# A change to a kernel

A Trainium2 kernel in Tile. Each change is traced through the code before it is run; then its result is given, and at the end why.

## The inputs

From the reference program:

~~~python
kernel_name = 'mk_conv_preact_d4_conv_nhwc128_8b66a7'
~~~

The reference program's inputs, by name, type and shape:

~~~text
x: float32 [4, 128, 128, 128]
L0_conv_w_off: float32 [72, 128]
L0_conv_b_off: float32 [72]
L0_conv_w_def: float32 [128, 128, 3, 3]
L1_conv_W: float32 [9, 128, 128]
L2_conv_Wself: float32 [128, 128]
L2_conv_Wm: float32 [128, 128]
L2_conv_Wk: float32 [128, 128]
L3_conv_norm_g: float32 [128]
L3_conv_norm_b: float32 [128]
L3_conv_left_w: float32 [128, 128]
L3_conv_left_b: float32 [128]
L3_conv_right_w: float32 [128, 128]
L3_conv_right_b: float32 [128]
L3_conv_lgate_w: float32 [128, 128]
L3_conv_lgate_b: float32 [128]
L3_conv_rgate_w: float32 [128, 128]
L3_conv_rgate_b: float32 [128]
L3_conv_ogate_w: float32 [128, 128]
L3_conv_ogate_b: float32 [128]
L3_conv_onorm_g: float32 [128]
L3_conv_onorm_b: float32 [128]
L3_conv_to_out_w: float32 [128, 128]
L3_conv_to_out_b: float32 [128]
~~~

## The kernel

This version passes the check below. Parts that the changes do not touch are left out, as marked.

~~~python
from contextlib import ExitStack
from itertools import chain
import concourse.bass as bass
import concourse.tile as tile
from concourse import mybir
from concourse.masks import make_identity
from concourse._compat import with_exitstack
F32 = mybir.dt.float32
I32 = mybir.dt.int32
BF16 = mybir.dt.bfloat16
AF = mybir.ActivationFunctionType
ALU = mybir.AluOpType
# ... lines 13 to 15 left out
P = 128
B = 4
S = 128
NG = 4
NK = 9
NL = NK * NG
CG = P // NG
GS = 4
NGN = P // GS
PADW = S + 2
# ... lines 26 to 31 left out
RY, RX = 3, 4
SY, SX = RY + 2, RX + 2
NS = SY * SX
LG = 32
LANES = LG * NG
CH = 8
NXB = S // RX
NG_X = NXB // 4
NYB = S // RY + 1
NSPLIT = 3
NPART = 2 * NSPLIT
KROWS = NPART * NG + 1
NLY = 2 * 3 * NG
OW = PADW + 2
# ... lines 46 to 77 left out
def gn_free(nc, c, work, keep, psum, stats, tag):
# ... lines 79 to 90 left out
    wide = work.tile([P, 2, NGN, GS], F32, name="gf_wide")
    nc.vector.tensor_copy(wide[:, 0], mcol.unsqueeze(2).to_broadcast([P, NGN, GS]))
    nc.vector.tensor_copy(wide[:, 1], d.unsqueeze(2).to_broadcast([P, NGN, GS]))
    col = psum.tile([P, 2], F32, name="gn_ps2", tag="gn_ps")
    for i in range(2):
        nc.tensor.matmul(
            col[:, i : i + 1], lhsT=wide[:, i].rearrange("p g r -> p (g r)"),
# ... lines 98 to 102 left out
def gn_part(nc, c, work, keep, psum, stats, tag, at="gn_ps"):
# ... lines 104 to 112 left out
    var_ps = psum.tile([P, 1], F32, name="gn_ps4", tag=at)
    nc.tensor.matmul(var_ps, lhsT=c.gmean, rhs=d, start=True, stop=True)
    var = work.tile([P, 1], F32, name="gp_var")
    nc.vector.tensor_copy(var, var_ps)
    return (mean, *scale_shift(nc, c, keep, mean, var, tag))
def gn_steps(nc, c, work, keep, psum, stats, tag, got):
    n = stats.shape[2]
    mv = work.tile([P, NGN, 2], F32, name="gf_mv")
    for g in range(NGN):
        nc.vector.bn_aggr(mv[:, g, :], stats[:, g, :, :].rearrange("p n s -> p (n s)", n=n))
        if g % 8 == 7:
            yield
    mean_bc = psum.tile([P, NGN], F32, name="gn_ps", tag="gn_ps")
    mcol = work.tile([P, NGN], F32, name="gf_mcol")
    nc.vector.tensor_copy(mcol, mv[:, :, 0])
    yield
    nc.tensor.matmul(mean_bc, lhsT=c.mean, rhs=mcol, start=True, stop=True)
    yield
    d = work.tile([P, NGN], F32, name="gf_d")
    nc.vector.tensor_tensor(d, mcol, mean_bc, ALU.subtract)
    nc.vector.tensor_tensor(d, d, d, ALU.mult)
    nc.vector.tensor_tensor(d, d, mv[:, :, 1], ALU.add)
    wide = work.tile([P, 2, NGN, GS], F32, name="gf_wide")
    nc.vector.tensor_copy(wide[:, 0], mcol.unsqueeze(2).to_broadcast([P, NGN, GS]))
    nc.vector.tensor_copy(wide[:, 1], d.unsqueeze(2).to_broadcast([P, NGN, GS]))
    yield
    col = psum.tile([P, 2], F32, name="gn_ps2", tag="gn_ps")
    for i in range(2):
        nc.tensor.matmul(
            col[:, i : i + 1], lhsT=wide[:, i].rearrange("p g r -> p (g r)"),
            rhs=c.mean[:, 0:1], start=True, stop=True,
        )
    yield
    mvp = work.tile([P, 2], F32, name="gf_mvp")
    nc.vector.tensor_copy(mvp, col)
    yield
    got.extend(scale_shift(nc, c, keep, mvp[:, 0:1], mvp[:, 1:2], tag))
    yield
def deform_layer(tc, c, small, x, w_off, b_off, w_def, x1, tabs, offs, offys):
# ... lines 152 to 158 stand in the diff
        ps_t = ctx.enter_context(tc.tile_pool(name="l0ps_t", bufs=1, space=PSUM))
        ps_v = ctx.enter_context(tc.tile_pool(name="l0ps_v", bufs=2, space=PSUM))
        ps_c = ctx.enter_context(tc.tile_pool(name="l0ps_c", bufs=1, space=PSUM))
        NPY, NPX = RY + 1, RX
        NPH = NPY + NPX
        KS = 3
        keep = ctx.enter_context(tc.tile_pool(name="l0keep", bufs=2))
        one = ctx.enter_context(tc.tile_pool(name="l0one", bufs=1))
        two = ctx.enter_context(tc.tile_pool(name="l0two", bufs=2))
        three = ctx.enter_context(tc.tile_pool(name="l0three", bufs=3))
        woff = wp.tile([P, 2 * NL], F32, name="woff")
        boff = wp.tile([2 * NL, 1], F32, name="boff")
        wdef = wp.tile([P, NK, P], F32, name="wdef")
        wsum = wp.tile([2 * NL, 1], F32, name="wsum")
        ranges = wp.tile([2 * NL, 2, B * S // RO], F32, name="ranges")
        spread = wp.tile([P, NPH, LANES], BF16, name="spread")
        lane_y = wp.tile([LANES, RY], F32, name="lane_y")
        places = [wp.tile([P, KS, RY, OW], BF16, name=f"places_{i}") for i in range(3)]
        wide = wp.tile([2 * NL, RO, OW + 2], F32, name="offwide")
# ... lines 178 to 213 stand in the diff
                    "p g (y x) -> p g y x", x=SX
                )
            downi = one.tile([1, RY, LANES], I32, name="downi", tag="rows")
            nc.gpsimd.memset(downi, 0)
            for i in range(RY):
                nc.gpsimd.iota(
                    lanes(downi[:, i]), pattern=[[0, NG], [-1, SY], [0, SX]], base=1 + i,
                    channel_multiplier=0,
                )
            down = one.tile([1, RY, LANES], F32, name="down", tag="rest")
            nc.gpsimd.tensor_copy(down, downi)
            awayi = two.tile([NG, NPH, LANES], I32, name="awayi", tag="x1c")
            nc.gpsimd.memset(awayi, 64)
            for i in range(NPY):
                nc.gpsimd.iota(
                    lanes(awayi[:, i]), pattern=[[0, NG], [1, SY], [0, SX]], base=-1 - i,
                    channel_multiplier=0,
                )
            for i in range(NPX):
                nc.gpsimd.iota(
                    lanes(awayi[:, NPY + i]), pattern=[[0, NG], [0, SY], [1, SX]], base=-1 - i,
                    channel_multiplier=0,
                )
            away = two.tile([NG, NPH, LANES], F32, name="away", tag="x1c")
            nc.gpsimd.tensor_copy(away, awayi)
            nc.gpsimd.affine_select(
                out=away, in_=away, pattern=[[0, NPH], [1, LANES]], compare_op=ALU.is_ge,
                fill=64.0, base=0, channel_multiplier=-LG,
            )
            nc.gpsimd.affine_select(
                out=away, in_=away, pattern=[[0, NPH], [-1, LANES]], compare_op=ALU.is_ge,
                fill=64.0, base=NS - 1, channel_multiplier=LG,
            )
            picks = one.tile([NG, 3, 4, 32], F32, name="picks", tag="rows")
            for i, sign in enumerate((1.0, -1.0, -1.0)):
                nc.gpsimd.memset(picks[:, i], sign)
            for i in range(2):
                first = 1 + NSPLIT * i
                nc.gpsimd.affine_select(
                    out=picks[:, i], in_=picks[:, i], pattern=[[0, 4], [1, 32]],
                    compare_op=ALU.is_ge, fill=0.0, base=-first, channel_multiplier=-NPART,
                )
                nc.gpsimd.affine_select(
                    out=picks[:, i], in_=picks[:, i], pattern=[[0, 4], [-1, 32]],
                    compare_op=ALU.is_ge, fill=0.0, base=first + NSPLIT - 1,
                    channel_multiplier=NPART,
                )
            nc.gpsimd.affine_select(
                out=picks[:, 2], in_=picks[:, 2], pattern=[[0, 4], [-1, 32]],
                compare_op=ALU.is_ge, fill=0.0, base=0, channel_multiplier=0,
# ... lines 264 to 270 stand in the diff
            for i in range(RY):
                nc.tensor.matmul(
                    lane_ps[:, i : i + 1], lhsT=down[:, i], rhs=c.ones[0:1, 0:1],
                    start=True, stop=True,
                )
            nc.vector.tensor_copy(lane_y, lane_ps)
            picks16 = one.tile([NG, 3, P], BF16, name="picks16", tag="ve")
            nc.vector.tensor_copy(picks16, picks.rearrange("g k q r -> g k (q r)"))
            kinds = three.tile([NG, 3, NPH * LANES], BF16, name="kinds", tag="v")
            flat = away.rearrange("g i l -> g (i l)")
            nc.vector.tensor_scalar(kinds[:, 2], flat, 0.0, None, ALU.is_equal)
            nc.vector.scalar_tensor_tensor(
                kinds[:, 0], flat, -1.0, kinds[:, 2], ALU.is_equal, ALU.subtract
            )
            nc.vector.scalar_tensor_tensor(
                kinds[:, 1], flat, 1.0, kinds[:, 0], ALU.is_equal, ALU.add
            )
            nc.vector.tensor_tensor(kinds[:, 1], kinds[:, 1], kinds[:, 2], ALU.subtract)
            to = spread.rearrange("p i l -> p (i l)")
            n = NPH * LANES // 2
            tp = ps_t.tile([P, KS + 1, 512], F32, name="t_ps")
            for h in range(2):
                at = slice(h * n, (h + 1) * n)
                for i in range(3):
                    nc.tensor.matmul(
                        tp[:, h, 0:n], lhsT=picks16[:, i], rhs=kinds[:, i, at],
                        start=i == 0, stop=i == 2,
                    )
                nc.scalar.copy(to[:, at], tp[:, h, 0:n])
            wsum_ps = ps_g.tile([2 * NL, 1], F32, name="wsum_ps", tag="gn_ps")
            nc.tensor.matmul(wsum_ps, lhsT=woff, rhs=c.ones[:, 0:1], start=True, stop=True)
            nc.vector.tensor_copy(wsum, wsum_ps)
            yield
        scales = {}
        def counted(b, dense):
            stats = one.tile([P, NGN, S // RC, 6], F32, name="stats0")
            for r in range(S // RC):
                if dense:
                    xc = three.tile([P, RC, S], F32, name="xc", tag="v")
                else:
                    xc = one.tile([P, RC, S], F32, name="xin")
# ... lines 312 to 317 stand in the diff
                        yield
            if not dense:
                look_ahead(b)
            got = []
            yield from gn_steps(nc, c, one, keep, ps_g, stats, "x", got)
            _, s, t = got
            across = ps_g.tile([2 * NL, 2, P], F32, name="st_ps", tag="gn_ps")
            for i, v in enumerate((s, t)):
                diag = one.tile([P, P], F32, name=f"diag_{i}")
                nc.vector.tensor_scalar(diag, c.ident, v, None, ALU.mult)
                nc.tensor.matmul(
                    across[:, i], lhsT=c.ones[:, 0 : 2 * NL], rhs=diag, start=True, stop=True
                )
            yield
            st = keep.tile([2 * NL, 2, P], F32, name="st")
            nc.vector.tensor_copy(st, across)
            koff = keep.tile([2 * NL, S], F32, name="koff")
            nc.vector.tensor_scalar(koff, st[:, 1], wsum, boff, ALU.mult, ALU.add)
            scales[b] = (s, t, st, koff)
            yield
        def prepared(b, y0):
            table = tabs[b]
            xc = one.tile([P, RC, S], F32, name="xin")
            nc.sync.dma_start(xc, x[b, :, y0 : y0 + RC, :])
            for _ in range(3):
                yield
            s, t, st, koff = scales[b]
            for h in range(0, RC, RO):
                if h % (2 * RO) == 0:
                    rows = one.tile([P, NG, CH, CG], F32, name="rows")
                pt = ps_g.tile([P, RO, P], F32, name="img_ps", tag="gn_ps")
                for i in range(RO):
                    nc.tensor.transpose(pt[:, i], xc[:, h + i, :], c.ident)
                yield
                h0 = h % (2 * RO)
                nc.scalar.activation(
                    rows[:, :, h0 : h0 + RO], pt.rearrange("p r (g c) -> p g r c", g=NG),
                    AF.Identity, bias=t, scale=s,
                )
                if h0:
                    ch = (y0 + h) // CH + 1
                    for q in range(RX):
                        src = rows[q:S:RX].rearrange("x g r c -> x (g r) c")
                        for sx, x0 in ((q + 2, 0), (q - 2, 1)):
                            if sx >= 0:
                                nc.sync.dma_start(
                                    table[ch, :, :, sx, x0 : x0 + NXB, :].rearrange(
                                        "g r x c -> x (g r) c"
                                    ),
                                    src,
                                )
                yield
                yield
                po = ps_g.tile([2 * NL, RO, S], F32, name="off_ps", tag="gn_ps")
                nc.tensor.matmul(po, lhsT=woff, rhs=xc[:, h : h + RO, :], start=True, stop=True)
# ... lines 373 to 378 stand in the diff
                )
                nc.gpsimd.tensor_tensor(
                    off, off, koff.unsqueeze(1).to_broadcast([2 * NL, RO, S]), ALU.add
                )
                yield
                n = (b * S + y0 + h) // RO
                def to(i):
                    return parts[:, i].rearrange("p (r c) -> p r c", c=OW)[:, :, 2 : S + 2]
                def high(t, c0):
                    halves = t.rearrange("p r c -> p (r c)").bitcast(BF16)
                    halves = halves.rearrange("p (r c two) -> p r c two", r=RO, two=2)
                    return halves[:, :, c0 : c0 + S, 1]
                rest = one.tile([2 * NL, RO, S], F32, name="rest")
                nc.scalar.copy(to(0), high(wide, 2))
                nc.gpsimd.tensor_tensor(rest, off, high(wide, 2), ALU.subtract)
                r0 = y0 + h + 2
                for kx in range(KS):
                    nc.sync.dma_start(
                        offys[b][:, r0 : r0 + RO, kx, :],
                        wide[2 * NG * kx : 2 * NG * (kx + 1), :, 2 - kx : 2 - kx + OW],
                    )
                nc.vector.tensor_reduce(ranges[:, 0, n : n + 1], off, AX.XY, ALU.max)
                yield
                nc.vector.tensor_reduce(ranges[:, 1, n : n + 1], off, AX.XY, ALU.min)
                nc.scalar.copy(to(1), high(rest, 0))
                nc.gpsimd.tensor_tensor(to(2), rest, high(rest, 0), ALU.subtract)
                yield
                nc.vector.tensor_scalar(
                    parts[:, NSPLIT:], parts[:, 0:NSPLIT], 0.0, None, ALU.max
                )
                nc.sync.dma_start(
                    offs[b].rearrange("(p n) l -> p n l", n=NPART)[:, :, r0 * OW : (r0 + RO) * OW],
# ... lines 411 to 417 stand in the diff
        def shifted(b, first, ky, row, count):
            whole = offs[b]
            return bass.AP(
                whole.tensor, whole.offset + first * WIDE + (row - ky + 2) * OW + 2,
                [[WIDE, NG * NPART], [NG * NPART * WIDE - 1, KS], [1, count]],
            )
        def same_on_lanes(b, g, row):
            whole = offys[b]
            return bass.AP(
                whole.tensor,
                whole.offset + (g * (S + 4) + row + 2) * KS * OW,
                [[0, LG], [(NG * (S + 4) - 1) * KS * OW, KS - 1], [1, RY * KS * OW]],
            )
        def load_places(b, j):
            t = places[(b * NYB + j) % 3]
            y = tent[(b * NYB + j) % 4]
            from_ = [(X0 + KS * NG * NPART * ky, ky) for ky in range(KS)] + [(0, KS - 1)]
            for q, (first, ky) in enumerate(from_):
                nc.sync.dma_start(
                    y[q * LG : (q + 1) * LG, 0 : KS - 1].rearrange("p i r k c -> p i (r k c)"),
                    same_on_lanes(b, q, RY * j),
                )
                nc.sync.dma_start(
                    t[32 * q + 1 : 32 * q + KROWS].rearrange("p k r c -> p k (r c)"),
                    shifted(b, first, ky, RY * j, RY * OW),
                )
            if j + 1 == NYB:
                for q in (KS - 1, KS):
                    first, ky = from_[q]
                    nc.sync.dma_start(
                        last[32 * q + 1 : 32 * q + KROWS].rearrange("p k r c -> p k (r c)"),
                        shifted(b, first, ky, PADW - 1, OW),
                    )
            return t
        def load_pixels(b, j):
            t = pixels[(b * NYB + j) % 3]
            p = 0
            while p < SY:
                ch, r = divmod(CH - 2 + RY * j + p, CH)
                n = min(SY - p, CH - r)
                for g in range(NG):
                    l0 = g * LG + p * SX
                    nc.sync.dma_start(
                        t[l0 : l0 + n * SX].rearrange("l x c -> l (x c)"),
                        tabs[b][ch, g, r : r + n].rearrange("r s x c -> (r s) (x c)"),
                    )
                p += n
            return t
        def spread_offsets(src, rows, taps):
            tp = ps_t.tile([P, KS + 1, 512], F32, name="t_ps")
            ph0 = 0 if rows == RY else RY
            for i in range(NPX):
                cs = slice(i, OW, RX)
                for q in (*taps, KS):
                    at = slice(32 * q, 32 * q + KROWS)
                    to = tp[0:LANES, q, 0 : rows * OW].rearrange("p (r c) -> p r c", c=OW)
                    if q < KS:
                        nc.tensor.matmul(
                            to[:, :, cs], lhsT=spread[at, NPY + i, :], rhs=src[at, :, cs],
                            start=True, stop=True,
                        )
                    elif i < rows:
                        nc.tensor.matmul(
                            to[:, i], lhsT=spread[at, ph0 + i, :], rhs=src[at, i],
                            start=True, stop=True,
                        )
            return tp
        def across(n, r):
            t = tent[n % 4][:, 0 : KS - 1, r].rearrange("p k x c -> p k (x c)")
            nc.scalar.activation(t, t, AF.Abs, bias=lane_y[:, r : r + 1])
        def lowered(n):
            t = tent[n % 4][:, 0 : KS - 1]
# ... lines 490 to 496 stand in the diff
                nc.vector.tensor_tensor(loaded, loaded, tx[:, 0 : KS - 1], ALU.mult)
            nc.vector.tensor_tensor(
                m, ty[:, 0:n].rearrange("p (r c) -> p r c", c=OW), tx[:, KS - 1], ALU.mult
            )
        def sample(m, pix, i, rows):
            n = rows * RX
            vp = ps_v.tile([P, 4 * n + 2 * rows], F32, name="v_ps")
            for h in range(5 if i + 1 == NG_X else 4):
                xb = 4 * i + h
                w = RX if xb < NXB else 2
                for g in range(NG):
                    at = slice(g * LG, g * LG + NS)
                    nc.tensor.matmul(
                        vp[g * CG : (g + 1) * CG, h * n : h * n + rows * w].rearrange(
                            "p (k c) -> p k c", c=w
                        ),
                        lhsT=pix[at, xb, :], rhs=m[at, :, RX * xb : RX * xb + w],
                        start=True, stop=True,
                    )
            return vp
        def keep_samples(vp, v, i, rows):
            n = rows * RX
            c0 = 4 * RX * i
            nc.scalar.copy(
                v[:, :, c0 : c0 + 4 * RX].rearrange("p k (h c) -> p k h c", c=RX),
                vp[:, 0 : 4 * n].rearrange("p (h k c) -> p k h c", h=4, c=RX),
            )
            if i + 1 == NG_X:
                nc.scalar.copy(
                    v[:, :, S:], vp[:, 4 * n :].rearrange("p (k c) -> p k c", c=2)
                )
        chunk = {}
        to_count = []
        def finish(b, y0, y1, pc, xr, stats):
            y = y0
            while y < y1:
                r = y % RC
                if r == 0:
                    chunk[b] = two.tile([P, RC, S], F32, name="x1c")
                n = min(RC - r, y1 - y)
                nc.vector.scalar_tensor_tensor(
                    chunk[b][:, r : r + n, :], pc[:, y - y0 : y - y0 + n, :], 0.0,
                    xr[:, y - y0 : y - y0 + n, :], ALU.max, ALU.add,
                )
                y += n
                if y % RC == 0:
                    to_count.extend(
                        (stats[:, g, y // RC - 1, :], chunk[b][:, :, g * GS : (g + 1) * GS])
                        for g in range(NGN)
                    )
                    nc.sync.dma_start(x1[b, :, y - RC : y, :], chunk[b])
        def count(n):
            for _ in range(min(n, len(to_count))):
# ... lines 550 to 556 stand in the diff
            for m, ((ky, at, v, k0, r0, r1), kx) in enumerate(todo):
                if m >= first and (m - first) % each == 0:
                    yield
                nc.tensor.matmul(
                    pc[:, at : at + r1 - r0, :], lhsT=wdef[:, 3 * ky + kx, :],
                    rhs=v[:, k0 // KS, r0:r1, kx, kx : kx + S],
                    start=m == 0, stop=m + 1 == len(todo),
                )
            yield
            finish(b, y0, y1, pc, xr, stats)
        def terms_of(j, before, now):
            if j == 0:
                return 0, 1, [(2, 0, now, 6, 2, 3), (1, 0, now, 3, 1, 2), (0, 0, now, 0, 0, 1)]
            return RY * j - 2, RY * j + 1, [
                (0, 0, before, 0, 1, 3), (1, 0, before, 3, 2, 3),
                (0, 2, now, 0, 0, 1), (2, 0, now, 6, 0, 3), (1, 1, now, 3, 0, 2),
            ]
        blocks = [(b, j) for b in range(B) for j in range(NYB)]
        norms = [None] * B
        ready = [0] * B
        given = [0] * B
        beside = {"now": None, "ahead": None, "norms": [], "count": 1, "row": (0, 0)}
        def x1_norm(b, stats):
            got = []
            yield from gn_steps(nc, c, one, small, ps_g, stats, f"x1_{b}", got)
            norms[b] = got[1:]
        def next_job():
            b, row = beside["row"]
            nb = next((i for i in range(b, B) if given[i] < S), B)
            lead = (nb - b) * S + (given[nb] if nb < B else 0) - row
            if beside["count"] <= min(nb, B - 1) or (lead > 20 and beside["count"] == b + 1 < B):
                beside["count"] += 1
                return counted(beside["count"] - 1, False)
            if nb < B:
                given[nb] += RC
                return prepared(nb, given[nb] - RC)
            return None
        def look_ahead(b):
            job = next_job()
            if job is not None:
                next(job)
            beside["ahead"] = job
        def step(b, row):
            beside["row"] = (b, row)
            if beside["now"] is None:
                if beside["norms"]:
                    beside["now"] = beside["norms"].pop(0)
                else:
                    beside["now"] = beside["ahead"] or next_job()
                    beside["ahead"] = None
                if beside["now"] is None:
                    return False
            try:
                next(beside["now"])
            except StopIteration:
                beside["now"] = None
            return True
        def need(b, row):
            while ready[b] <= min(row, S - 1):
                step(b, row)
        rows_in = {}
        def spread_row(n, kx):
            return spread_offsets(rows_in[n][:, kx], RY, range(KS))
        def multiply(n, kx, tp):
            t = tent[n % 4][:, :, :, kx]
            tents(tp, t[:, KS - 1], t[:, 0 : KS - 1], RY)
        def load_row(n):
            if n < len(blocks):
                b, j = blocks[n]
                need(b, RY * j + 3)
                rows_in[n] = load_places(b, j)
        order = {getattr(mybir.EngineType, e) for e in ("PE", "Activation", "DVE", "Pool", "SP")}
        ctx.enter_context(tc.manual_schedule(engines=order))
        nc.scalar.dma_start(woff[:, NLY:], w_off[:, NLY:])
        nc.scalar.dma_start(boff[NLY:], b_off[:, NLY:].rearrange("o n -> n o"))
        for kx in range(KS):
            at = slice(2 * NG * kx, 2 * NG * (kx + 1))
            nc.scalar.dma_start(
                woff[:, at].rearrange("p (i g) -> p i g", g=NG),
                w_off[:, 0:NLY].rearrange("p (i k g) -> p i k g", k=KS, g=NG)[:, :, kx],
            )
            nc.scalar.dma_start(
                boff[at],
                b_off[:, 0:NLY].rearrange("o (i k g) -> i k g o", k=KS, g=NG)[:, kx],
            )
        nc.scalar.dma_start(wdef, w_def)
# ... lines 643 to 649 stand in the diff
            if i == 10:
                next(beside["now"])
        for n in range(3):
            load_row(n)
        pixel_tiles = {n: load_pixels(*blocks[n]) for n in range(2)}
        for n in range(2):
            for r in range(RY):
                across(n, r)
            lowered(n)
        for kx in range(KS):
            multiply(0, kx, spread_row(0, kx))
        vps, before, convs, stats = None, None, iter(()), None
        for n, (b, j) in enumerate(blocks):
            pix = pixel_tiles.pop(n)
            m = tent[n % 4].rearrange("p k r x c -> p (k r x) c")
            more = n + 1 < len(blocks)
            end = j + 1 == NYB
            if end:
                me = one.tile([LANES, KS, 1, OW], F32, name="me")
            v = three.tile([P, KS, RY, KS, PADW], F32, name="v")
            vk = v.rearrange("p k r x c -> p (k r x) c")
            for i in range(NG_X):
                if i == 2:
                    load_row(n + 3)
                    if n + 2 < len(blocks):
                        pixel_tiles[n + 2] = load_pixels(*blocks[n + 2])
                kx = i // 2
                batch = more and i in (0, 2, 4)
                if batch:
                    tp = spread_row(n + 1, kx)
                if vps is not None:
                    keep_samples(*vps)
                if i % 2 == 0:
                    next(convs, None)
                    next(convs, None)
                vps = sample(m, pix, i, NK * RY), vk, i, NK * RY
                if batch:
                    multiply(n + 1, kx, tp)
                if n + 2 < len(blocks) and i > 4:
# ... lines 689 to 691 left out
                if end and i in (3, 5, 7):
                    kx = (i - 3) // 2
                    tents(spread_offsets(last[:, kx], 1, (KS - 1,)), me[:, kx], None, 1)
                count(6)
                for _ in range(2 if ready[b] < min(S, RY * j + 29) else 1):
                    step(b, RY * j + 2)
# ... lines 698 to 706 left out
            else:
                keep_samples(*vps)
                vps = None
                ve = one.tile([P, 1, 1, KS, PADW], F32, name="ve")
                vek = ve.rearrange("p k r x c -> p (k r x) c")
                for i in range(NG_X):
                    keep_samples(sample(me[:, :, 0], pix, i, KS), vek, i, KS)
# ... lines 714 to 721 left out
        ends = wp.tile([2 * NL, 2], F32, name="ends")
        nc.vector.tensor_reduce(ends[:, 0:1], ranges[:, 0], AX.X, ALU.max)
        nc.vector.tensor_reduce(ends[:, 1:2], ranges[:, 1], AX.X, ALU.min)
        most = wp.tile([2 * NL, 1], F32, name="most")
# ... lines 726 to 732 left out
        row = wp.tile([1, 1], F32, name="most_row")
        nc.vector.tensor_reduce(row, most_ps, AX.X, ALU.max)
        nc.vector.tensor_scalar(row, row, 1.0, None, ALU.is_gt)
        far = small.tile([1, 1], I32, name="far")
        nc.vector.tensor_copy(far, row)
# ... lines 738 to 742 left out
def deform_general(tc, c, norms, x, w_off, b_off, w_def, x1, imgs):
    nc = tc.nc
    RC = 16
    RB = 4
    YB = 8
    with ExitStack() as ctx:
        wp = ctx.enter_context(tc.tile_pool(name="l0w", bufs=1))
        keep = ctx.enter_context(tc.tile_pool(name="l0keep", bufs=2))
        one = ctx.enter_context(tc.tile_pool(name="l0one", bufs=1))
        two = ctx.enter_context(tc.tile_pool(name="l0two", bufs=2))
        three = ctx.enter_context(tc.tile_pool(name="l0three", bufs=3))
# ... lines 754 to 758 left out
        woff = wp.tile([P, 2 * NL], F32, name="woff")
        nc.scalar.dma_start(woff, w_off)
        wdef = wp.tile([P, NK, P], F32, name="wdef")
        nc.scalar.dma_start(wdef, w_def)
        base = wp.tile([P, 2, 3, 3, NG], F32, name="base")
        basei = wp.tile([P, 2, 3, 3, NG], I32, name="basei")
# ... lines 765 to 772 left out
        boff = wp.tile([P, 2 * NL], F32, name="boff")
        nc.scalar.dma_start(boff, b_off.partition_broadcast(P))
        nc.vector.tensor_tensor(base, base, boff, ALU.add)
        rowi = wp.tile([P, S], I32, name="rowi")
        nc.gpsimd.iota(rowi, pattern=[[1, S]], base=0, channel_multiplier=0)
        row = wp.tile([P, S], F32, name="row")
        nc.vector.tensor_copy(row, rowi)
        groupi = wp.tile([P, NK, NG], I32, name="groupi")
# ... lines 781 to 783 left out
        group = wp.tile([P, NK, NG], F32, name="group")
# ... lines 785 to 788 left out
        wsum = wp.tile([P, 2 * NL], F32, name="wsum")
        nc.vector.tensor_copy(wsum, wsum_ps)
        rim = wp.tile([104, 5, 3 * 2 * CG], F32, name="rim")
        nc.vector.memset(rim, 0.0)
        for img in imgs:
            edge = img.rearrange("(p r x) e -> p r (x e)", p=104, r=5)
            nc.scalar.dma_start(edge[:, :, 0 : 2 * CG], rim[:, :, 0 : 2 * CG])
            nc.scalar.dma_start(edge[:, :, (PADW * 2 - 3) * 2 * CG :], rim)
        def norm_and_table(b):
            stats = one.tile([P, NGN, S // RC, 6], F32, name="stats0")
            for r in range(S // RC):
# ... lines 800 to 803 left out
                yield
            _, s, t = gn_free(nc, c, one, keep, ps_g, stats, "x")
# ... lines 806 to 808 left out
            yield
            table = imgs[b].rearrange("(y x) (k e) -> x y k e", x=PADW, k=2)
            def block():
                return three.tile([P, YB, NG, 2, CG], F32, name="pair")
            def put(tile_, y, n):
                src = tile_[:, 0:n].rearrange("p y g k e -> p (y g) (k e)")
                rows = slice(y * NG, (y + n) * NG)
                nc.sync.dma_start(table[1 : S + 1, rows, 0, :], src)
                nc.scalar.dma_start(table[0:S, rows, 1, :], src)
            now = block()
            nc.vector.memset(now[:, 0, :, 0, :], 0.0)
            for y0 in range(0, S, YB):
                xr = two.tile([P, YB, S], F32, name="xrows")
                nc.sync.dma_start(xr, x[b, :, y0 : y0 + YB, :])
# ... lines 823 to 826 left out
                for h in range(0, YB, 4):
                    pt = ps_i.tile([P, 4, NG, CG], F32, name="img_ps")
                    for i in range(4):
                        nc.tensor.transpose(
                            pt[:, i].rearrange("p g e -> p (g e)"), xr[:, h + i, :], c.ident
# ... lines 832 to 845 left out
                yield
            put(now, S, 2)
            yield
        def samples(b, y0, s, koff, xr):
            po = ps_o.tile([P, RB, 2 * NL], F32, name="off_ps", tag="off_ps")
            for i in range(RB):
                nc.tensor.matmul(po[:, i, :], lhsT=xr[:, i, :], rhs=woff, start=True, stop=True)
# ... lines 853 to 857 left out
            nc.vector.tensor_tensor(
                p[:, :, 0, :], p[:, :, 0, :],
                row[:, y0 : y0 + RB].unsqueeze(2).to_broadcast([P, RB, NL]), ALU.add,
# ... lines 861 to 872 left out
            at = two.tile([P, RB, NL], F32, name="at")
# ... lines 874 to 890 left out
        for b in range(B):
            ahead = norm_and_table(b + 1) if b + 1 < B else iter(())
            s, koff = got[b]
            stats = one.tile([P, NGN, S // RC, 6], F32, name="stats1")
            for y0 in range(0, S, RB):
                xr = three.tile([P, RB, S], F32, name="xres")
                nc.sync.dma_start(xr, x[b, :, y0 : y0 + RB, :])
                idx, wt = samples(b, y0, s, koff, xr)
                if y0 % RC == 0:
                    x1c = two.tile([P, RC, S], F32, name="x1c")
                pc = ps_c.tile([P, RB, S], F32, name="conv_ps")
                for i in range(RB):
                    gt = three.tile([P, NL, 4 * CG], F32, name="gather")
# ... lines 904 to 908 left out
                    corners = gt.rearrange("p l (k e) -> p (l k) e", e=CG)
                    weights = wt[:, i].rearrange("p l a b -> p (l a b)")
                    nc.vector.tensor_tensor(
                        corners, corners, weights.unsqueeze(2).to_broadcast([P, NL * 4, CG]), ALU.mult
                    )
                    nc.vector.tensor_tensor(
                        gt[:, :, 0 : 2 * CG], gt[:, :, 0 : 2 * CG], gt[:, :, 2 * CG : 4 * CG], ALU.add
                    )
                    val = two.tile([P, NK, NG * CG], F32, name="val")
                    nc.vector.tensor_tensor(
                        val.rearrange("p k (g e) -> p (k g) e", g=NG),
                        gt[:, :, 0:CG], gt[:, :, CG : 2 * CG], ALU.add,
# ... lines 921 to 932 left out
                r0 = y0 % RC
                nc.vector.scalar_tensor_tensor(
                    x1c[:, r0 : r0 + RB, :].rearrange("p h w -> p (h w)"),
                    pc.rearrange("p h w -> p (h w)"), 0.0,
                    xr.rearrange("p h w -> p (h w)"), ALU.max, ALU.add,
                )
                if r0 + RB == RC:
                    for g in range(NGN):
                        nc.vector.bn_stats(
                            stats[:, g, y0 // RC, :], x1c[:, :, g * GS : (g + 1) * GS]
                        )
                    nc.sync.dma_start(x1[b, :, y0 + RB - RC : y0 + RB, :], x1c)
# ... lines 945 to 947 left out
            for to, v in zip(norms[b], gn_free(nc, c, one, keep, ps_g, stats, "x1")[1:]):
# ... lines 949 to 951 left out
def scan_layer(tc, c, small, x1, w, norms, x2T, later):
    nc = tc.nc
    RB = 4
    N = COUNT[0]
    WP = N + 5
    CH = 16
    NCH = S // CH
# ... lines 959 to 961 left out
    with ExitStack() as ctx:
        wp = ctx.enter_context(tc.tile_pool(name="l1w", bufs=1))
        two = ctx.enter_context(tc.tile_pool(name="l1two", bufs=2))
        three = ctx.enter_context(tc.tile_pool(name="l1three", bufs=3))
# ... lines 966 to 969 left out
        stats = wp.tile([P, 2, B, CH, 6], F32, name="stats2")
        parts_of = wp.tile([P, B, NCH, 2], F32, name="parts2")
        wt = wp.tile([P, TAPS, P], F32, name="wconv")
        nc.scalar.dma_start(wt, w.rearrange("k i o -> i k o"))
        taps = wt.rearrange("i (a r) o -> i r a o", r=PHASES)
        less2 = wp.tile([P, PHASES, P], F32, name="less2")
        nc.vector.tensor_scalar(less2, taps[:, 2], -1.0, None, ALU.mult)
        both = {}
        for name, one, other in (
            ("w01", taps[:, 0], taps[:, 1]), ("w12", taps[:, 1], taps[:, 2]),
        ):
            both[name] = wp.tile([P, PHASES, P], F32, name=name)
            nc.vector.tensor_tensor(both[name], one, other, ALU.add)
        both["w012"] = wp.tile([P, PHASES, P], F32, name="w012")
        nc.vector.tensor_tensor(both["w012"], both["w01"], taps[:, 2], ALU.add)
        add, less = ALU.add, ALU.subtract
        carry = [wp.tile([P, 2 * PHASES, B, WP], F32, name=f"carry_{i}") for i in range(2)]
# ... lines 987 to 1012 left out
        def product(to, terms):
            n = to.shape[2]
            todo = [(wgt[:, a], src, at + a) for wgt, src, at in terms for a in range(PHASES)]
            for i, (wgt, src, at) in enumerate(todo):
                nc.tensor.matmul(
                    to, lhsT=wgt, rhs=src[:, :, at : at + n],
# ... lines 1019 to 1024 left out
        def summed(ch, i):
            if ch < 0:
                return
            now = stats[:, ch % 2]
            if i < B:
                nc.vector.bn_aggr(parts_of[:, i, ch], now[:, i].rearrange("p n s -> p (n s)"))
            to = sum_w[:, :, ch * CH : (ch + 1) * CH]
# ... lines 1032 to 1041 left out
        for y in range(S):
# ... lines 1043 to 1067 left out
            def kept_sum(to, one, other):
                if y + 1 < S:
                    nc.vector.tensor_tensor(kept(new, to, N), kept(new, one, N), kept(new, other, N), add)
# ... lines 1071 to 1111 left out
            to_count.extend(
                (stats[:, y // CH % 2, b, y % CH, :], x2c[:, b, i]) for b in range(B)
# ... lines 1114 to 1117 left out
            summed(y // CH - 1, y % CH)
# ... lines 1119 to 1130 left out
        away = wp.tile([P, B, NCH], F32, name="away2")
# ... lines 1132 to 1139 left out
def weave(*parts):
    done = [0] * len(parts)
    out = []
    for _ in range(sum(map(len, parts))):
        n = min(
            (i for i in range(len(parts)) if done[i] < len(parts[i])),
            key=lambda i: (2 * done[i] + 1) / len(parts[i]),
        )
        out.append(parts[n][done[n]])
# ... lines 1149 to 1194 left out
        at = slice(512 * part, min(512 * (part + 1), WCAT))
# ... lines 1196 to 1202 left out
def message_and_triangle(tc, c, x2T, x3d, gates, counted, w, out):
# ... lines 1204 to 1214 left out
    with ExitStack() as ctx:
        wp = ctx.enter_context(tc.tile_pool(name="l3w", bufs=1))
# ... lines 1217 to 1219 left out
        one = ctx.enter_context(tc.tile_pool(name="l3one", bufs=1))
        two = ctx.enter_context(tc.tile_pool(name="l3two", bufs=2))
        three = ctx.enter_context(tc.tile_pool(name="l3three", bufs=3))
        four = ctx.enter_context(tc.tile_pool(name="l3four", bufs=4))
        five = ctx.enter_context(tc.tile_pool(name="l3five", bufs=5))
# ... lines 1225 to 1256 left out
        normed = [wp.tile([P, JB, P], F32, name=f"normed_{i}") for i in range(2)]
# ... lines 1258 to 1260 left out
        def prelude(b):
# ... lines 1262 to 1280 left out
            def sums():
                s2, t2 = v["s"], v["t"]
                v["ws"] = one.tile([P, P], F32, name="ws")
# ... lines 1284 to 1286 left out
                msg = one.tile([P, 2, S], F32, name="msg")
# ... lines 1288 to 1295 left out
            def messages():
                z = v["z"] = one.tile([P, 2, S], F32, name="z")
                nc.vector.tensor_copy(z, v["ps"])
                v["zs"] = one.tile([P, 1], F32, name="zs")
                nc.vector.tensor_reduce(v["zs"], z.rearrange("p a s -> p (a s)"), AX.X, ALU.add)
                sx = one.tile([P, 1], F32, name="sx")
                nc.vector.tensor_reduce(sx, sum_w[:, b], AX.X, ALU.add)
                v["ps"] = small_ps([P, 1], "sum_ps")
                nc.tensor.matmul(v["ps"], lhsT=v["ws"], rhs=sx, start=True, stop=True)
# ... lines 1305 to 1324 left out
        def sums_of(b):
# ... lines 1326 to 1361 left out
            def means():
                _, _, less, lessb, squares = got[b]
                kept_columns(b, 0)
                e = part["e"] = one.tile([P, 1], F32, name="e3")
# ... lines 1366 to 1368 left out
                lg = part["lg"] = one.tile([P, 1], F32, name="lg3")
                nc.vector.tensor_copy(lg, pg)
            def variances():
                _, _, less, lessb, squares = got[b]
                d = one.tile([P, 1], F32, name="d3")
# ... lines 1374 to 1378 left out
                var = part["var"] = one.tile([P, 1], F32, name="var3")
# ... lines 1380 to 1394 left out
        def factors(stats, name):
            sm = one.tile([P, JG], F32, name="f_sum")
            nc.vector.tensor_tensor(sm, stats[:, :, 1], stats[:, :, 4], ALU.add)
            df = one.tile([P, JG], F32, name="f_dif")
            nc.vector.tensor_tensor(df, stats[:, :, 1], stats[:, :, 4], ALU.subtract)
            nc.vector.tensor_tensor(df, df, df, ALU.mult)
            v = one.tile([P, JG], F32, name="f_var")
# ... lines 1402 to 1536 left out
        def given(b):
# ... lines 1538 to 1543 left out
            def load_x3(k):
                xr = five.tile([P, JB, S], F32, name="x3cols")
                nc.sync.dma_start(xr, x3d[b, :, k * JB : (k + 1) * JB, :])
                pend[k] += (xr,)
# ... lines 1548 to 1569 left out
            def put(k):
                a, xr = pend[k]
                po = ps_g.tile([P, JB, P], F32, name="out_ps", tag="ps_g")
                for j in range(JB):
                    nc.tensor.matmul(
                        po[:, j], lhsT=xr[:, j], rhs=c.ident, is_transpose=True,
# ... lines 1576 to 1578 left out
                if k % 4:
                    nc.scalar.copy(xr, po)
                else:
                    nc.vector.tensor_copy(xr, po)
                pend[k] = xr
# ... lines 1584 to 1615 left out
        held = []
        for b in range(B):
# ... lines 1618 to 1636 left out
            parts = given(b)
            kept = NG_J // 2 if b + 1 < B else NG_J
            run(weave(list(chain(*parts[:kept])), ahead[2 * FIRST :]))
            held = list(chain(*parts[kept:]))
@with_exitstack
def tile_preact_convs(ctx: ExitStack, tc: tile.TileContext, x, w_off, b_off, w_def, w_conv,
                      wself_T, wm_T, wk_T, *rest):
    nc = tc.nc
    *w3, out = rest
    cpool = ctx.enter_context(tc.tile_pool(name="consts", bufs=1))
    small = ctx.enter_context(tc.tile_pool(name="small", bufs=1))
    dram = ctx.enter_context(tc.tile_pool(name="dram", bufs=1, space=DRAM))
    c = make_consts(nc, cpool)
    imgs = [
        dram.tile([PADW * NG * PADW, 4 * CG], F32, name=f"img_{b}") for b in range(B)
    ]
    tabs = [dram.tile([S // CH + 2, NG, CH, SX, NXB + 1, CG], F32, name=f"tab_{b}") for b in range(B)]
    offs = [
        dram.tile([(2 * NL - NLY) * NPART, (S + 4) * OW], BF16, name=f"off_{b}") for b in range(B)
    ]
    offys = [dram.tile([2 * NG, S + 4, 3, OW], F32, name=f"offy_{b}") for b in range(B)]
# ... lines 1658 to 1661 left out
    norms, far = deform_layer(tc, c, small, x, w_off, b_off, w_def, x1, tabs, offs, offys)
    with tc.If(nc.values_load(far, min_val=0, max_val=1) > 0):
# ... lines 1664 to 1704 left out
~~~

## The check

Each version is built for the chip and then run in the instruction-level simulator with its race detector on. The run must end, and the outputs must be finite and agree with the reference within bounds. A version can fail by a data race, a semaphore race, a deadlock, NaN or inf, wrong values, a read of memory that it has not written, or a refusal by the build. The simulator fills memory that was never written with NaN and refuses most reads of bytes that still belong to an earlier tile. Tile gives a tile its slot at its first write; tiles of one tag take their slots in the order in which the code first writes them, while other ready work may be reordered; a deadlock over slots is found when the kernel is built. The race detector takes semaphore waits and drains, with what follows from them, as order. Queue order serves between TensorE's matmuls and transposes, except in the row-tile case below; on another engine it does not order a compute instruction's write after an earlier compute instruction's read, whatever the distance. It also counts as data races, when nothing orders them, two engines on one PSUM bank and 32-partition quadrant, reads included; two matmuls from different row tiles of one tiling mode into one bank and quadrant; and two Pool instructions in which different Q7 cores both read or both write the same 16 partitions, the cores being counted from each operand's start partition. A wait on an engine's compute instruction covers its earlier compute instructions. Most reads of SBUF or PSUM bytes last written under another tensor's name are refused, padding included.

## Change 1, to the kernel above

~~~diff
--- before.py
+++ after.py
@@ -152,7 +152,7 @@
     nc = tc.nc
     RC = 16
     RO = 4
-    LOAD_STEPS = 3
+    LOAD_STEPS = 8
     with ExitStack() as ctx:
         wp = ctx.enter_context(tc.tile_pool(name="l0w", bufs=1))
         ps_g = ctx.enter_context(tc.tile_pool(name="l0ps_g", bufs=1, space=PSUM))
@@ -178,36 +178,26 @@
         tent = [wp.tile([LANES, KS, RY, KS, OW], F32, name=f"tent_{i}") for i in range(4)]
         last = wp.tile([P, 3, 1, OW], BF16, name="places_last")
         pixels = [wp.tile([P, NXB + 1, CG], F32, name=f"pixels_{i}") for i in range(3)]
-        parts = wp.tile([2 * NL, NPART, RO * OW], BF16, name="parts")
-        def rims():
-            zero = two.tile([P, 2 * SX * P], F32, name="zero", tag="x1c")
-            nc.vector.memset(zero, 0.0)
-            zoff = zero[0 : 2 * NL - NLY, 0 : NPART * OW].bitcast(BF16)
-            zoff = zoff.rearrange("p (n l) -> p n l", n=NPART)
-            row = (NXB + 1) * CG
-            for b in range(B):
-                for ch, r0, n in ((0, CH - 2, 2), (S // CH + 1, 0, 1)):
-                    for g in range(NG):
-                        nc.scalar.dma_start(
-                            tabs[b][ch, g, r0 : r0 + n].rearrange("r s x c -> (r s) (x c)"),
-                            zero[0 : n * SX, 0:row],
-                        )
-                for xb, s0, s1 in ((0, 0, 2), (NXB, 2, SX)):
-                    for sx in range(s0, s1):
-                        nc.scalar.dma_start(
-                            tabs[b][1 : S // CH + 1, :, :, sx, xb, :].rearrange(
-                                "h g r c -> (h g r) c"
-                            ),
-                            zero[0:S, 0:P].rearrange("p (i c) -> p i c", c=CG),
-                        )
-                rows_ = offs[b].rearrange("(p n) l -> p n l", n=NPART)
-                nc.scalar.dma_start(rows_[:, :, 0 : 2 * OW], zoff)
-                nc.scalar.dma_start(rows_[:, :, (S + 2) * OW :], zoff)
-                for r0 in (0, S + 2):
-                    nc.scalar.dma_start(
-                        offys[b][:, r0 : r0 + 2].rearrange("p r k c -> p (r k c)"),
-                        zero[0 : 2 * NG, 0 : 2 * KS * OW],
-                    )
+        halves = [wp.tile([2 * NL, NPART, RO * OW], BF16, name=f"parts_{i}") for i in range(2)]
+        def rims(b):
+            zero = one.tile([P, KS * OW], F32, name="zero", tag="rest")
+            nc.gpsimd.memset(zero, 0.0)
+            zoff = zero[0:96].bitcast(BF16).rearrange("p (n l) -> p n l", n=KS)
+            for ch, r0, n in ((0, CH - 2, 2), (S // CH + 1, 0, 1)):
+                for g in range(NG):
+                    edge = tabs[b][ch, g, r0 : r0 + n].rearrange("r s x c -> (r s x c)")
+                    yield edge.rearrange("(p l) -> p l", p=16 * n), zero[0 : 16 * n]
+            for xb, s0, s1 in ((0, 0, 2), (NXB, 2, SX)):
+                for sx in range(s0, s1):
+                    yield (
+                        tabs[b][1 : S // CH + 1, :, :, sx, xb, :].rearrange("h g r c -> (h g r) c"),
+                        zero[0:S, 0:P].rearrange("p (i c) -> p i c", c=CG),
+                    )
+            rows_ = offs[b].rearrange("(p n) l -> p n l", n=KS)
+            yield rows_[:, :, 0 : 2 * OW], zoff
+            yield rows_[:, :, (S + 2) * OW :], zoff
+            for r0 in (0, S + 2):
+                yield offys[b][:, r0 : r0 + 2].rearrange("p r k c -> p r (k c)"), zero[0 : 4 * NG]
         def tables():
             def lanes(t):
                 return t.rearrange("p (g s) -> p g s", s=LG)[:, :, 0:NS].rearrange(
@@ -264,7 +254,7 @@
             )
             for t in (*places, last):
                 nc.gpsimd.memset(t, 1.0)
-            for t in (wide, parts):
+            for t in (wide, *halves):
                 nc.gpsimd.memset(t, 0.0)
             yield
             lane_ps = ps_g.tile([LANES, RY], F32, name="lane_ps", tag="gn_ps")
@@ -312,6 +302,10 @@
                 nc.sync.dma_start(xc, x[b, :, r * RC : (r + 1) * RC, :])
                 for _ in range(1 if dense else LOAD_STEPS):
                     yield
+                if not dense and r == 0:
+                    for out, src in rims(b):
+                        nc.sync.dma_start(out, src)
+                        yield
                 for g in range(NGN):
                     nc.vector.bn_stats(stats[:, g, r, :], xc[:, :, g * GS : (g + 1) * GS])
                     if g % 8 == 7:
@@ -373,6 +367,7 @@
                 if h + RO == RC:
                     look_ahead(b)
                 yield
+                parts = halves[h // RO % 2]
                 off = wide[:, :, 2 : S + 2]
                 nc.vector.tensor_tensor(
                     off, po, st[:, 0].unsqueeze(1).to_broadcast([2 * NL, RO, S]), ALU.mult
@@ -411,7 +406,6 @@
                     parts[NLY:],
                 )
                 ready[b] = y0 + h + RO
-                yield
                 yield
         WIDE = (S + 4) * OW
         X0 = (2 * NL - NLY - NL) * NPART
@@ -490,7 +484,7 @@
             nc.vector.tensor_scalar(t, t, 1.0, 0.0, ALU.subtract, ALU.min)
         def tents(tp, m, loaded, rows):
             n = rows * OW
-            ty = two.tile([LANES, RY * OW], F32, name="ty")
+            ty = one.tile([LANES, RY * OW], F32, name="ty")
             nc.scalar.copy(ty[:, 0:n], tp[0:LANES, KS, 0:n])
             tx = tp[0:LANES, 0:KS, 0:n].rearrange("p k (r c) -> p k r c", c=OW)
             if loaded is not None:
@@ -550,7 +544,7 @@
                 nc.vector.bn_stats(*to_count.pop(0))
         def convolved(b, y0, y1, terms, stats, first, each):
             n = y1 - y0
-            xr = one.tile([P, RY, S], F32, name="xres")
+            xr = two.tile([P, RY, S], F32, name="xres")
             nc.sync.dma_start(xr[:, 0:n], x[b, :, y0:y1, :])
             pc = ps_c.tile([P, RY, S], F32, name="conv_ps")
             todo = [(term, kx) for term in terms for kx in range(3)]
@@ -643,7 +637,8 @@
         beside["now"] = next_job()
         building = tables()
         next(building)
-        rims()
+        for out, src in rims(0):
+            nc.scalar.dma_start(out, src)
         for i, _ in enumerate(counted(0, True)):
             if i == 5:
                 next(building)
~~~

### Trace

1. Hunks, in order.
- `LOAD_STEPS` goes from 3 to 8. It adds yields only.
- `parts` becomes two tiles, `halves` (`parts_0`, `parts_1`). `rims()` becomes a generator `rims(b)`. Its `zero` moves from pool `two`, tag `x1c`, VectorE memset, to pool `one`, tag `rest`, [128, 396] fp32, Pool memset.
- The memset loop covers `(wide, *halves)`.
- `counted` runs `rims(b)` on the SP queue for images that are not dense, at r = 0.
- `prepared` picks `parts = halves[h // RO % 2]`, and one trailing yield goes.
- `ty` moves from two slots to one; `xres` moves from one to two.
- `rims(0)` is now issued from the ACT queue after the first `next(building)`.

2. `LOAD_STEPS`. The indices 5 and 10 belong to `counted(0, True)`, which takes `range(1)` in place of `LOAD_STEPS`, so they do not move. `need` loops `while ready[b] <= min(row, S - 1)` and calls `step` until the rows exist; extra yields only delay them. Nothing counts on the number 3 in the printed lines.

3. Shapes in `rims`. OW = 132, so KS*OW = 396. An edge of `tabs[b]` is n*6*33*32 = n*6336 elements; over p = 16n that is 396 each, matching `zero[0 : 16 * n]`. For n = 2 this is 32 partitions, for n = 1 it is 16.
The columns: `(h g r)` = 16*4*8 = 512 rows of 32, against [128, 4, 32]; this is the old pair, now inside 396 columns.
`offs[b]` has 48*6 = 288 rows; n = KS gives 96 by 3, and both ends are 2*OW = 264 wide. `zero[0:96]` as bf16 is 792 = 3*264. They match.
`offys`: [8, 2, 396] against [16, 396], 6336 elements each, p before r in both. The SBUF side steps partitions only in dim 0, which is what the Trainium skill's DMA rules ask.

4. Is the rim region still complete? `prepared` writes `sx = q + 2` at xb 0..31 and `sx = q - 2` at xb 1..32. That leaves xb 32 for s 2..5 and xb 0 for s 0, 1, which are exactly `(NXB, 2, SX)` and `(0, 0, 2)`. `load_pixels` starts at row 6 of chunk 0 and ends at 6 + 126 + 4 = 136, that is chunk 17 row 0. Both lie in the rims. `offs` and `offys` rows 0, 1, 130 and 131 are written, and `r0 = y0 + h + 2` covers 2..129. The coverage is whole.

5. Does each image get its rims before it is read? Image 0 gets them from `rims(0)`. For b of 1 and up, `next_job` returns `counted` whenever `beside["count"] <= min(nb, B - 1)`, so `prepared(nb)` can be returned only after `counted(nb)` was. `prepared` takes `scales[b]`, set at the end of `counted`, and the rows are read only after `need`. The DRAM tiles carry the write-to-read dependencies across the two queues.

6. Tag `rest`, one slot, is the main suspicion. Its tiles in order of first write are `down`, then `zero` of image 0, then the `rest` and `zero` tiles. `down` is written in the first part of `tables()`. Its last read is `lhsT=down[:, i]` after the yield, which is run at i == 5, later in the code than the memset of `zero`. Thus the memset has to wait for matmuls that are written after it. Is that a cycle?
- Pool: the memset of `zero` waits for the three matmuls into `lane_ps`. Pool instructions queued behind it wait too.
- ACT: the rim DMAs wait for the memset; the copies of `tp` into `spread` wait behind them.
- PE: the `lane_ps` matmuls need `down` (Pool, before the memset), `c.ones`, and tag `gn_ps`, not taken earlier in the printed part of this layer. No printed matmul of this layer precedes them.
- DVE: `bn_stats` of the first `xc` needs only the SP load.
No arrow from those matmuls leads back to the memset or to the ACT queue, so with order kept per engine the PE runs ahead, `down` is released, and `zero` gets the slot. Only an order held across all engines would close the loop; `manual_schedule(engines=order)` names engines, and its inside is not printed.

7. Does the second part of `tables()` need something from behind the rims? `kinds` needs `away`, written by Pool earlier. `kinds` takes the third `v` slot after `xc` of r = 0 and 1; a later `xc` waits for the matmuls that read it. Those need `picks16` from DVE, whose source `picks` is written before the yield. `wsum_ps` needs `woff`, whose DMAs are ahead of the rims on ACT. Nothing blocks.

8. Later uses of the tag. Within one `counted(b, False)` the rim DMAs finish being issued before another job is taken, since `step` runs one `now`. `look_ahead` advances a job by one step, which for both kinds of job issues only an `xin` load. So no `rest` is written between the memset and the last rim DMA. The preceding `rest` was last read by `to(1)` and `to(2)`, earlier in the code, so the wait points backwards.
Pool on Pool: `rest` and `zero` both start at partition 0, so each 16 partitions belong to one core; the slot change carries the wait for the earlier reads.

9. `halves`. For h = 0, 4, 8, 12 the index runs 0, 1, 0, 1. `to` closes over `parts`, and it is called only before the next assignment. `high` has its own local `halves`, which does not shadow the list in `prepared`. Both tiles are zeroed, and only columns 2..129 of parts 0..2 and their maxima are rewritten, so the padding that goes to `offs` is zero in each. The memset precedes any `prepared`.

10. `ty` with one slot: ACT writes it, DVE reads it within the same `tents` call, and the next ACT copy waits for a read already written. There is no cycle. `xres` with two slots loosens a wait.

11. Space. Growth is 6336 for `parts_1`, plus 1536 for `xres`, less 1584 for `ty`: 6288 bytes before padding. `zero` adds none, since `rest` already has 2048 and `x1c` remains 8192. The visible tiles of this layer come to roughly 190 to 200 KB against about 212992 bytes; outer pools and some tiles are left out, so the exact total cannot be formed. No overflow is shown.

12. Weighing. The riskiest new access is `nc.gpsimd.memset(zero, 0.0)` into the slot of `down`, with readers still to come; it is closed by the `lane_ps` matmuls depending on nothing behind that memset. What remains is how the scheduler treats that forward wait, and the unseen space total. Rims, padding and order hold, so the forecast is a pass, with a slot deadlock as the chief alternative.

Verdict before the run: it passes the check (chance of passing: 69 in 100).

### Result

The version passed the check. It also gave the right result on a Trainium2 chip.

## Why change 1 passed

A near version deadlocked:

~~~text
DeadlockException: Deadlock detected!
Tile rest_1477 (needed by I-1479, InstTensorTensor from kernel.py::388) is waiting for a slot of tag 'rest' (without tag= or offset=, a tile's tag is its name) of pool 'l0one' (bufs=1); all of that tag's slots are held by zero_1418.
Tile v_ps_1528 (needed by I-1529, InstMatmult from kernel.py::503) is waiting for a slot of tag 'v_ps' (without tag= or offset=, a tile's tag is its name) of pool 'l0ps_v' (bufs=2); all of that tag's slots are held by v_ps_1456, v_ps_1488.
If the tiles on a line above must be live at the same time, raise bufs= for their tag or give some of them another tag.
  line 1696, in kernel: with _tile.TileContext(nc) as tc:
~~~

From that version to this one:

~~~diff
--- before.py
+++ after.py
@@ -294,8 +294,4 @@
         scales = {}
         def counted(b, dense):
-            if not dense:
-                for out, src in rims(b):
-                    nc.sync.dma_start(out, src)
-                    yield
             stats = one.tile([P, NGN, S // RC, 6], F32, name="stats0")
             for r in range(S // RC):
@@ -307,4 +303,8 @@
                 for _ in range(1 if dense else LOAD_STEPS):
                     yield
+                if not dense and r == 0:
+                    for out, src in rims(b):
+                        nc.sync.dma_start(out, src)
+                        yield
                 for g in range(NGN):
                     nc.vector.bn_stats(stats[:, g, r, :], xc[:, :, g * GS : (g + 1) * GS])
~~~

The place that could most easily break is the single slot of tag `rest`, shared by `zero` and the `rest` tile of `prepared`. In its last block `prepared` calls `look_ahead`, which does one `next(job)`, before that block writes `rest`.

In the near version the first `next` of `counted(b, False)` wrote `zero` and issued one rim DMA. The other rim DMAs, also readers of `zero`, came only after the suspended `prepared` job had ended. The message fits: `rest_1477`, needed by I-1479, an InstTensorTensor (`tensor_tensor(rest, off, ...)`, the first write of the tile that `prepared` names `rest`), waits for `zero_1418`. The remaining rim DMAs stand on the SP queue behind `prepared`'s DMA of `parts`, which needs `rest`, so the ring closes. The `v_ps` line is likely a consequence.

Here the first `next` issues only the `xin` load. With `if not dense and r == 0` after the `LOAD_STEPS` yields, the memset of `zero` runs only once `counted` is `beside["now"]`; `step` takes no other job until it ends, and its own `look_ahead` comes after all rim DMAs.

The message shows that `zero` still holds the only slot, and the check's text says that a tile gets its slot at its first write. Tile releases a tile only after all its accessors. That the SP queue keeps the code's order is not in the check's text: `manual_schedule(engines=order)` names SP, and the deadlock agrees with it, since rim DMAs moved ahead of the DMA of `parts` would have freed the slot. The chip run also gave the right result.

The trace in hindsight. Step 8 decided it: `look_ahead` "issues only an `xin` load", so no `rest` is written between the memset and the last rim DMA. The near version broke just that. 

Step 12 named another access as riskiest, the memset of image 0's `zero` into the slot of `down`. The pass settles that forward wait, which step 6 left to the unprinted inside of `manual_schedule`, and the space total, for which step 11's 190 to 200 KB was an estimate over left-out tiles. The net growth recounts to 6336 + 1536 - 1584 = 6288 bytes before padding.

To carry over. When a generator job that may be advanced one step ahead gains a tile in a one-slot tag, list what its first `next` writes. Check that every reader of that tile is issued before the suspended job next writes the tag.
